# A change to a kernel

A Trainium2 kernel in raw Bass. Each change is traced through the code before it is run; then its result is given, and at the end why.

## The inputs

From the reference program:

~~~python
kernel_name = 'mk_adaln_d1_jaxref_r8_807a4a'
~~~

The reference program's inputs, by name, type and shape:

~~~text
L0_attn_x: float32 [16, 256, 128]
L0_attn_W_Q: float32 [128, 128]
L0_attn_W_K: float32 [128, 128]
L0_attn_W_V: float32 [128, 128]
L0_attn_W_O: float32 [128, 128]
L0_ffn_ln_w: float32 [128]
L0_ffn_Wg: float32 [128, 8]
L0_ffn_bg: float32 [8]
L0_ffn_W1a: float32 [8, 128, 512]
L0_ffn_b1a: float32 [8, 512]
L0_ffn_W1b: float32 [8, 128, 512]
L0_ffn_b1b: float32 [8, 512]
L0_ffn_W2: float32 [8, 512, 128]
L0_ffn_b2: float32 [8, 128]
L0_c: float32 [16, 128]
L0_wmod: float32 [128, 768]
~~~

## The kernel

This version passes the check below. Parts that the changes do not touch are left out, as marked.

~~~python
from contextlib import ExitStack
import numpy as np
import concourse.bass as bass
from concourse import mybir
F32 = mybir.dt.float32
F16 = mybir.dt.float16
BF16 = mybir.dt.bfloat16
I32 = mybir.dt.int32
U32 = mybir.dt.uint32
ALU = mybir.AluOpType
ACT = mybir.ActivationFunctionType
AX = mybir.AxisListType
P = 128
B, S, D = 16, 256, 128
H, DK = 16, 8
E, K, F = 8, 2, 512
NS = S // P
HG = 4
SLOT = P // HG
FB = F // P
TS = 256
NT = (B * S * K + E * (TS - 1)) // TS
EARLY_B = 11
EARLY = -(-(EARLY_B * S * K - E * (TS - 1)) // TS)
REGION = B * S + TS
ROWS = E * REGION + TS
ROWW = D + 4
W_IDX, W_WGT = D, D + 1
NOUT = B * S * K
CHUNK = F // NS
SM_SCALE = float(1.0 / np.sqrt(np.float32(DK)))
EPS_LN = 1e-5
EPS_RMS = float(np.finfo(np.float32).eps)
MASKED = -1e30
ROW = S // 4
NC = S // ROW
PAIRS = 2
# ... lines 38 to 44 left out
AT_CHUNK = {(c, n): FIRST_COL[u] + at for u, unit in enumerate(BY_KEY) for c, n, at in unit}
C_COS, C_SIN, C_E, C_BASE, C_TOK, C_POW, C_EXP, C_J = 0, 8, 24, 32, 40, 44, 48, 50
# ... lines 47 to 49 left out
        self.sem, self.names = sem, names.split()
    def after(self, n, name):
        return times(n, len(self.names), self.names.index(name) + 1)
def times(n, k, c=0):
    if isinstance(n, int):
        return n * k + c
    m, r, unroll = n
    return m * (unroll * k) + (r * k + c)
def plus(n, by):
    if isinstance(n, int):
        return n + by
    m, r, unroll = n
    return m + (r + by) // unroll, (r + by) % unroll, unroll
def due(count):
    return not isinstance(count, int) or count > 0
def build(nc, x_in, wq, wk, wv, wo, ln_w, wg, bg, w1a, b1a, w1b, b1b, w2, b2, c_in, wmod, const32,
          const16, constb, dummy_in, out):
    ctx = ExitStack()
    with ctx:
# ... lines 69 to 72 left out
        def steps(name, names):
            return Steps(sem(name), names)
# ... lines 75 to 98 left out
        we_hi = sb("we_hi", [P, 3, E * F], F16)
        we_lo = sb("we_lo", [P, 3, E * F], F16)
        dummy_sb = sb("dummy_sb", [P, NS, ROWW])
        x_sb = sb("x_sb", [P, B * NS, D])
        wstage = sb("wstage", [P, 2, 3, CHUNK])
        st0 = sb("st0", [P, NS, 6])
        mv = sb("mv", [P, 2, NS, 2])
        ve = sb("ve", [P, 2, NS])
        rstd = sb("rstd", [P, 2, NS])
        xhat0 = sb("xhat0", [P, NS, D])
# ... lines 109 to 137 left out
        chosen = sb("chosen", [P, NS, K, E])
# ... lines 139 to 141 left out
        den = sb("den", [P, NS])
        rank = sb("rank", [P, NS, E])
        filled = sb("filled", [P, E])
        at_e = sb("at_e", [P, NS, K, E])
        pos_f = sb("pos_f", [P, NS, K])
        pos_i = sb("pos_i", [P, 2, NS, K], I32)
        tok = c32[:, C_TOK:C_TOK + K * NS].rearrange("p (k s) -> p k s", s=NS)
        send = sb("send", [P, 2, K, NS, ROWW])
        tab = sb("tab", [P, 8, E + 2])
        tab_i = sb("tab_i", [P, 2, E], I32)
        cmp_j = sb("cmp_j", [P, NT + 1, E + 1])
        tj = sb("tj", [P, 5, NT + 1])
        tile_e = sb("tile_e", [P, NT + 1], I32)
        tile_row = sb("tile_row", [P, NT + 1], I32)
        g_in = sb("g_in", [P, 4, NS, ROWW])
        number_of = sb("number_of", [P, 4, NS], I32)
        weight_of = sb("weight_of", [P, 4, NS])
        xt = sb("xt", [P, 2, 2, TS], F16)
        hh = sb("hh", [P, 2, FB, TS], F16)
        hl = sb("hl", [P, 2, FB, TS], F16)
        yb = sb("yb", [P, 2, NS, D])
        silu_a = sb("silu_a", [P, FB, TS])
        later = qk_tok[:].rearrange("p r s h w -> p (r s h w)").bitcast(F32)
        h32 = later[:, 0:FB * TS].rearrange("p (f t) -> p f t", t=TS)
        y_sb = later[:, FB * TS:FB * TS + 4 * NS * D].rearrange("p (r s d) -> p r s d", s=NS, d=D)
        gb_sb = v_aug[:, 0:2].rearrange("p r c j g w -> p (r c j g w)").rearrange("p (b d) -> p b d", d=D)
        free = we_lo[:].rearrange("p n f -> p (n f)").bitcast(F32)
        def last(start, blocks):
            return free[:, start * NS * D:(start + blocks) * NS * D]
        y_in = last(0, 8).rearrange("p (r s k d) -> p r s k d", s=NS, k=K, d=D)
# ... lines 172 to 174 left out
        banks = [ctx.enter_context(nc.psum_tensor(f"bank{i}", [P, 512], F32)) for i in range(8)]
        row_bank, col_bank = banks[0:2], banks[2:4]
        o_bank, chain_a, chain_b, tail_bank = banks[4:8]
        chain_b16 = chain_b[:].bitcast(F16)
# ... lines 179 to 186 left out
        setup_act = steps("setup_act", "silu w_t b1")
# ... lines 188 to 194 left out
        vecn = steps("vecn", "stats0 stats1 aggr0 aggr1 xhat0 xhat1")
# ... lines 196 to 199 left out
        low_weights = sem("low_weights")
# ... lines 201 to 207 left out
        pool3a = steps("pool3a", "resid")
        pe3b = steps("pe3b", "xn_t logits")
        vec3b = steps("vec3b", "stats0 stats1 aggr0 aggr1 xhat0 xhat1 ms")
        vec_xn = steps("vec_xn", "xn0 xn1")
        logits_ready = sem("logits_ready")
        vec3c = steps("vec3c", "max0 max1 idx0 idx1 chosen member gap")
        act3b = steps("act3b", "sq0 sq1")
        act_xn = steps("act_xn", "xn_t xn_hi")
        gap_exp = sem("gap_exp")
        act_place = steps("act_place", "copy")
# ... lines 218 to 224 stand in the diff
        padded = sem("padded")
        g_arrived = [sem(f"g_arrived{r}") for r in range(4)]
        named = steps("named", "number weight")
        pe_x = sem("pe_x")
        act_x = sem("act_x")
        pe_ab, act_silu, vec_h, act_hh, vec_hl = sem("pe_ab"), sem("act_silu"), sem("vec_h"), sem("act_hh"), sem("vec_hl")
        pe_y, vec_y, act_y = sem("pe_y"), sem("vec_y"), sem("act_y")
        y_sent = [sem(f"y_sent{r}") for r in range(4)]
        y_back = [sem(f"y_back{r}") for r in range(4)]
        pool_sum, vec_gate, vec_res = sem("pool_sum"), sem("vec_gate"), sem("vec_res")
# ... lines 235 to 240 left out
        def norms_of(norm, routing):
            return slice(0 if norm else 1, 2 if routing else 1)
# ... lines 243 to 290 left out
        w2_v = w2.rearrange("e (h c f) d -> e h f c d", h=NS, f=P)
        block = ctx.enter_context(nc.Block())
        @block.sync
        def _(sp):
# ... lines 295 to 307 left out
            for n, b1 in enumerate((b1a, b1b)):
                sp.dma_start(b1_rows[:, n, :], b1.rearrange("e (c f) -> (e c) f", f=P)).then_inc(b1_in_sem, 16)
            sp.dma_start(dummy_sb[:], dummy_in.rearrange("(s p) w -> p s w", p=P)).then_inc(dummy_in_sem, 16)
            sp.wait_ge(init_pool, 1)
            def iteration(i, sending, placing, routing, closing, s2, s1, s0, norm):
                if i == -1:
                    sp.wait_ge(setup_vec.sem, len(setup_vec.names))
                    sp.dma_start(mod_rows, mod_sb[:]).then_inc(mod_out, 16)
                    sp.wait_ge(dummy_in_sem, 16)
                    sp.dma_start(rows[E * REGION:, :].rearrange("(s p) w -> p s w", p=P), dummy_sb[:]).then_inc(dummies_out, 16)
                if i == 0:
                    sp.wait_ge(mod_out, 16)
                if s1:
                    place_max(i + 1, 0)
                if norm:
# ... lines 323 to 329 stand in the diff
                if i == B - 1:
                    sp.wait_ge(early_table.sem, len(early_table.names))
                    sp.wait_ge(sent[0], 64 * ((EARLY_B + 1) // 2))
                    sp.wait_ge(sent[1], 64 * (EARLY_B // 2))
                    for n in range(4):
                        load(tile_number(n))
                if s2:
                    if due(pool3b.after(i - 2, "shifted")):
                        sp.wait_ge(pool3b.sem, pool3b.after(i - 2, "shifted"))
                    sp.dma_start(mod_b[:, i % 2, :], mod_rows[i:i + 1, :].broadcast_to([P, 4 * D])).then_inc(mod_in[i % 2], 16)
# ... lines 340 to 348 left out
            def load(j):
                r = j[1]
                if due(times(plus(j, -4), 1, 1)):
                    sp.wait_ge(pe_x, times(plus(j, -4), 1, 1))
                    sp.nop(nofuse=True)
                    sp.wait_ge(named.sem, named.after(plus(j, -4), "weight"))
                    sp.nop(nofuse=True)
                v = sp.value_load(tile_row[0:1, bass.ds(times(j, 1), 1)], min_val=0, max_val=ROWS - TS)
                sp.dma_start(g_in[:, r, :, :], rows[bass.ds(v, TS), :].rearrange("(s p) w -> p s w", p=P)).then_inc(g_arrived[r], 16)
            def pad_experts():
                ends = [sp.alloc_register(f"end{n}") for n in range(4)]
                for first in range(0, E, 4):
                    sp.load(ends, tab_i[0:1, 0, first:first + 4])
                    for end in ends:
                        v = sp.snap(end, min_val=0, max_val=ROWS - TS)
                        sp.dma_start(rows[bass.ds(v, TS), :].rearrange("(s p) w -> p s w", p=P), dummy_sb[:]).then_inc(padded, 16)
            def place_max(b, half):
                pair = pair_of(b, half)
                sp.wait_ge(max_turned, 2 * b + half + 1)
                for c in range(NC):
                    to = qk_t[2 * SLOT * pair + 3 * DK + c:2 * SLOT * pair + 2 * SLOT:SLOT, b % 3, 0:HG, :]
                    for n in range(2):
                        at = ROW * c + SLOT * n
                        sp.dma_start(to[:, :, at:at + SLOT], nmax_t[SLOT * n + 3 * DK + c:P:ROW, b % 2, pair]).then_inc(max_in[half][b % 2], 16)
# ... lines 373 to 376 left out
            sp.wait_ge(sent[0], 64 * B // 2)
            sp.wait_ge(sent[1], 64 * B // 2)
# ... lines 379 to 383 left out
            back = outs.rearrange("(p b s k) d -> b p s k d", s=NS, p=P, k=K)
            def finish(n):
                m, r, _ = n
                if due(times(plus(n, -4), 1, 1)):
                    sp.wait_ge(pool_sum, times(plus(n, -4), 1, 1))
# ... lines 389 to 393 left out
        def _(pool):
# ... lines 395 to 400 left out
            nc.gpsimd.memset(send[:], 0.0).then_inc(init_pool, 1)
# ... lines 402 to 404 left out
            def send_rows(b, n):
                s, k = n // K, n % K
                pool.wait_ge(vec_place.sem, vec_place.after(b, "pos_i"))
                pool.wait_ge(act_place.sem, act_place.after(b, "copy"))
                pool.nop(nofuse=True)
                pool.indirect_dma_start(out=rows, out_offset=bass.IndirectOffsetOnAxis(ap=pos_i[:, b % 2, s, k:k + 1], axis=0),
                                        in_=send[:, b % 2, k, s, :], in_offset=None).then_inc(sent[b % 2], 16)
            def iteration(i, sending, placing, routing, closing, s2, s1, s0, norm):
                bn, b0, b1, bb, bs, bz = i + 3, i + 2, i + 1, i - 2, i - 3, i - 4
                drained = 3 * (i - B)
                if i == B:
                    name_rows(tile_number(0))
                    name_rows(tile_number(1))
                if i > B:
                    scatter(tile_number(drained - 2))
# ... lines 420 to 426 stand in the diff
                    nc.gpsimd.tensor_tensor(xs, xs, gated[:], ALU.add).then_inc(pool3a.sem, 1)
                if sending:
                    send_rows(bz, 0)
                if placing:
                    pool.wait_ge(act_xn.sem, act_xn.after(bs, "xn_hi"))
                    words = send[:, bs % 2, 0, :, 0:D].bitcast(F16)
                    nc.gpsimd.tensor_tensor(words[:, :, D:2 * D], xn[:], words[:, :, 0:D], ALU.subtract).then_inc(low_xn, 1)
                if norm or routing:
                    norms = norms_of(norm, routing)
                    pool.wait_ge(var_ready, i + 4)
                    nc.gpsimd.tensor_tensor(rstd[:, norms], ve[:, norms], power[:, norms], ALU.pow).then_inc(rstd_ready, 1)
# ... lines 438 to 442 left out
                if routing:
                    par = bb % 2
                    pool.wait_ge(vec3b.sem, vec3b.after(bb, "xhat1"))
                    nc.gpsimd.tensor_tensor(h_s[:], xhat3[:], mod_b[:, par, 2 * D:3 * D].unsqueeze(1).broadcast_to([P, NS, D]), ALU.mult).then_inc(pool3b.sem, 1)
                    pool.wait_ge(pool3b.sem, pool3b.after(bb, "scaled"))
                    nc.gpsimd.tensor_tensor(h_m[:], h_s[:], mod_b[:, par, D:2 * D].unsqueeze(1).broadcast_to([P, NS, D]), ALU.add).then_inc(pool3b.sem, 1)
# ... lines 449 to 455 left out
                if placing and i >= B:
                    pool.wait_ge(vec3c.sem, vec3c.after(bs, "gap"))
# ... lines 458 to 469 left out
            def add_turned(b, s):
                pool.wait_ge(vec0.sem, vec0.after(b, f"sin{s}"))
                nc.gpsimd.tensor_tensor(turned[:, s], turn_c[:, s], turn_s[:, s], ALU.add).then_inc(pool0.sem, 1)
            def low_queries(b, s):
                slots = qk_tok[:, b % 2, s].rearrange("p h (c w) -> p h c w", w=DK)
                pool.wait_ge(vec0.sem, vec0.after(b, f"hi{s}"))
                nc.gpsimd.tensor_tensor(slots[:, 0:H, 1, :], turned[:, s, 0:H], slots[:, 0:H, 0, :], ALU.subtract).then_inc(pool0.sem, 1)
            def low_keys(b, s):
                slots = qk_tok[:, b % 2, s].rearrange("p h (c w) -> p h c w", w=DK)
                pool.wait_ge(act0.sem, act0.after(b, f"khi{s}"))
                nc.gpsimd.tensor_tensor(slots[:, H:, 2, :], turned[:, s, H:], slots[:, H:, 0, :], ALU.subtract).then_inc(pool0.sem, 1)
            def name_rows(j):
                m, r, _ = j
                pool.wait_ge(g_arrived[r], times((m, 0, 1), 16, 16))
                if due(times((m, 0, 1), 32)):
                    pool.wait_ge(y_sent[r], times((m, 0, 1), 32))
                pool.nop(nofuse=True)
                nc.gpsimd.tensor_copy(number_of[:, r], g_in[:, r, :, W_IDX].bitcast(I32)).then_inc(named.sem, 1)
                nc.gpsimd.tensor_copy(weight_of[:, r], g_in[:, r, :, W_WGT]).then_inc(named.sem, 1)
            def scatter(j, more=True):
                r = j[1]
                if more:
                    name_rows(plus(j, 2))
# ... lines 493 to 503 left out
            def finish(n):
                m, r, _ = n
                pool.wait_ge(y_back[r], times((m, 0, 1), 16, 16))
                if due(times(plus(n, -4), 1, 1)):
                    pool.wait_ge(vec_gate, times(plus(n, -4), 1, 1))
                nc.gpsimd.tensor_tensor(ysum[:, r], y_in[:, r, :, 0, :], y_in[:, r, :, 1, :], ALU.add).then_inc(pool_sum, 1)
            in_fours(pool, 0, B, finish)
        @block.scalar
        def _(act):
# ... lines 513 to 521 left out
            nc.scalar.activation(w_t[:], banks[2][:].rearrange("p (n d) -> p n d", d=D), ACT.Copy).then_inc(setup_act.sem, 1)
            act.wait_ge(setup_vec.sem, 2)
            act.wait_ge(init_pool, 4)
            def iteration(i, sending, placing, routing, closing, s2, s1, s0, norm):
                b0, b1, ba, bb, bs = i + 2, i + 1, i - 1, i - 2, i - 3
# ... lines 527 to 529 left out
                if i == -1:
                    act.wait_ge(setup_pe.sem, 4)
                    nc.scalar.activation(b1_sb[:], o_bank[:, 0:2 * E * FB].rearrange("p (n c) -> p n c", n=2), ACT.Copy).then_inc(setup_act.sem, 1)
                for k in range(NK):
                    if i >= B:
                        tile_step(*tile_of(i, k))
                    if s2:
                        act.wait_ge(cols_ready, NK * i + k + 1)
                        if due(HG * (2 * i + k // 6 - 1)):
# ... lines 539 to 541 left out
                    if closing:
                        if k == 5:
                            act.wait_ge(probs_used, HG * 2 * (ba + 1))
                            nc.scalar.activation(o_t[:, ba % 2], o_bank[:].rearrange("p (g t) -> p g t", t=S), ACT.Copy).then_inc(group_saved, 1)
                        if k == 11:
                            act.wait_ge(pe3a.sem, pe3a.after(ba, "on_t"))
                            nc.scalar.activation(on_sb[:], tail_bank[:, 0:S], ACT.Copy).then_inc(act3a.sem, 1)
                    if placing:
                        if k == 3:
                            act.wait_ge(pe3b.sem, pe3b.after(bs, "xn_t"))
                            nc.scalar.activation(xn_t[:], tail_bank[:, 0:S], ACT.Copy).then_inc(act_xn.sem, 1)
                            if due(64 * (bs // 2)):
                                act.wait_ge(sent[bs % 2], 64 * (bs // 2))
                            nc.scalar.activation(send[:, bs % 2, 0, :, 0:D].bitcast(F16)[:, :, 0:D], xn[:], ACT.Copy).then_inc(act_xn.sem, 1)
                        if k == 7:
                            act.wait_ge(low_xn, bs + 1)
                            nc.scalar.activation(send[:, bs % 2, 1, :, 0:D].bitcast(F16), send[:, bs % 2, 0, :, 0:D].bitcast(F16), ACT.Copy).then_inc(act_place.sem, 1)
                        if k == 9 and i < B:
                            act.wait_ge(vec3c.sem, vec3c.after(bs, "gap"))
# ... lines 561 to 565 left out
                    if s1 and k == 1:
                        act.wait_ge(later_turned, b1 + 1)
                        if due(b1 - 2):
                            act.wait_ge(cols_ready, NK * (b1 - 2))
                        nc.scalar.activation(qk_t[:, b1 % 3, :, P:], chain_b16.rearrange("p (j t) -> p j t", t=P), ACT.Copy).then_inc(later_saved, 1)
                    if s0:
# ... lines 572 to 574 left out
                        if k == 8:
                            act.wait_ge(wstage_in[b0 % 2], 48 * (b0 // 2 + 1))
                            nc.scalar.activation(we_hi[:, :, CHUNK * b0:CHUNK * b0 + CHUNK], wstage[:, b0 % 2], ACT.Copy).then_inc(act0.sem, 1)
                        if k == 5:
                            act.wait_ge(v_ready, 2 * (b0 + 1))
                            if due(2 * HG * (b0 - 2)):
                                act.wait_ge(probs_used, 2 * HG * (b0 - 2))
                            for n in range(2):
                                rows_n = slice(ROW * n, ROW * n + ROW)
                                nc.scalar.activation(v_aug[rows_n, b0 % 3, :, :, :, 2 * DK * n:2 * DK * n + DK], tail_bank[rows_n, 0:S].rearrange("p (c j g w) -> p c j g w", j=HG, g=PAIRS, w=DK), ACT.Copy).then_inc(act0.sem, 1)
                        if k in (6, 7):
                            t = (6, 7).index(k)
                            act.wait_ge(pool0.sem, pool0.after(b0, f"turn{t}"))
                            slots = qk_tok[:, b0 % 2, t].rearrange("p h (c w) -> p h c w", w=DK)
                            nc.scalar.activation(slots[:, H:, 0:2, :], turned[:, t, H:].unsqueeze(2).broadcast_to([P, H, 2, DK]), ACT.Copy).then_inc(act0.sem, 1)
                        if k == 10:
                            act.wait_ge(pe0.sem, pe0.after(b0, "t0"))
                            if due(b0 - 2):
                                act.wait_ge(cols_ready, NK * (b0 - 2))
                            nc.scalar.activation(qk_t[:, b0 % 3, :, 0:P], chain_b16.rearrange("p (j t) -> p j t", t=P), ACT.Copy).then_inc(act0.sem, 1)
                if i == B - 1:
                    save_x(tile_number(0))
            def save_x(j):
# ... lines 598 to 604 stand in the diff
                    act.wait_ge(pe_y, times(plus(j, -2), 1, 1))
                nc.scalar.activation(hh[:, j[1] % 2, f], h32[:, f], ACT.Copy).then_inc(act_hh, 1)
            def weigh(j):
                r = j[1]
                if due(times((j[0], 0, 1), 32)):
                    act.wait_ge(y_sent[r], times((j[0], 0, 1), 32))
                act.wait_ge(vec_y, times(j, 1, 1))
                act.wait_ge(named.sem, named.after(j, "weight"))
                for s in range(NS):
                    nc.scalar.activation(y_sb[:, r, s], yb[:, r % 2, s], ACT.Copy, scale=weight_of[:, r, s:s + 1]).then_inc(act_y, 1)
            known_experts, read_next_experts, read_first_experts = experts_of(act)
            def tile_step(j, f, more=True):
                e = known_experts(j)[0]
                act.wait_ge(pe_ab, times(j, FB, f + 1))
                if due(times(plus(j, -1), FB, f + 1)):
                    act.wait_ge(vec_h, times(plus(j, -1), FB, f + 1))
                nc.scalar.activation(silu_a[:, f], banks[f][:, 0:TS], ACT.Silu, bias=b1_sb[:, 0, bass.ds(e * FB + f, 1)]).then_inc(act_silu, 1)
                if f == 1 and more:
                    save_x(plus(j, 1))
                if f == 2 and due(times(plus(j, -1), 1)):
                    weigh(plus(j, -2))
# ... lines 626 to 647 left out
        def _(vec):
# ... lines 649 to 656 left out
            def moments(b, vecs, st, mv):
                vec.wait_ge(vecs.sem, vecs.after(b, "stats1"))
                vec.nop(nofuse=True)
                for s in range(NS):
                    nc.vector.bn_aggr(mv[:, s], st[:, s]).then_inc(vecs.sem, 1)
            def variance(i, norm, routing):
                norms = norms_of(norm, routing)
                if norm:
                    vec.wait_ge(vecn.sem, vecn.after(i + 3, "aggr1"))
                if routing:
                    vec.wait_ge(vec3b.sem, vec3b.after(i - 2, "aggr1"))
                nc.vector.scalar_tensor_tensor(out=ve[:, norms], in0=mv[:, norms, :, 1], scalar=EPS_LN, in1=mv[:, norms, :, 1], op0=ALU.add, op1=ALU.max).then_inc(var_ready, 1)
            def normed(i, b, vecs, mv, rstd, xhat):
                vec.wait_ge(rstd_ready, i + 4)
                for s in range(NS):
                    nc.vector.tensor_scalar(xhat[:, s], x_sb[:, NS * b + s, :],
                                            mv[:, s, 0:1], rstd[:, s:s + 1], ALU.subtract, ALU.mult).then_inc(vecs.sem, 1)
# ... lines 674 to 690 left out
            def max_of(b, u):
# ... lines 692 to 694 left out
                if u == 0 and due(b):
# ... lines 696 to 698 left out
            def turn_max(b, half):
                vec.wait_ge(max_ready, NQ * b + LAST_QUERY[half] + 1)
                if due(b // 2):
# ... lines 702 to 711 left out
            def gate_out(b):
                par = b % 2
                vec.wait_ge(pe_wo, b + 1)
                vec.wait_ge(mod_in[par], 16 * (b // 2 + 1))
                nc.vector.tensor_tensor(gated[:], tail_bank[:, 0:S].rearrange("p (s d) -> p s d", d=D),
                                        mod_b[:, par, 0:D].unsqueeze(1).broadcast_to([P, NS, D]), ALU.mult).then_inc(gated_ready, 1)
            def mean_square(b):
                vec.wait_ge(act3b.sem, act3b.after(b, "sq1"))
                nc.vector.tensor_scalar(ms[:], ssum[:], 1.0 / D, EPS_RMS, ALU.mult, ALU.add).then_inc(vec3b.sem, 1)
# ... lines 721 to 724 left out
            def route(b, part):
                if part == 0:
                    vec.wait_ge(pe3b.sem, pe3b.after(b, "logits"))
                    nc.vector.tensor_tensor(logits[:], chain_a[:, 0:NS * E].rearrange("p (s e) -> p s e", e=E),
                                            bg_sb[:].unsqueeze(1).broadcast_to([P, NS, E]), ALU.add).then_inc(logits_ready, 1)
# ... lines 730 to 738 left out
                if part == 2:
                    vec.wait_ge(vec3c.sem, vec3c.after(b, "idx1"))
                    nc.vector.tensor_tensor(chosen[:], c32[:, C_E:C_E + E].unsqueeze(1).unsqueeze(1).broadcast_to([P, NS, K, E]),
                                            top_i[:, :, 0:K].unsqueeze(3).broadcast_to([P, NS, K, E]), ALU.is_equal).then_inc(vec3c.sem, 1)
                    vec.wait_ge(vec3c.sem, vec3c.after(b, "chosen"))
                    nc.vector.tensor_tensor(member[:], chosen[:, :, 0], chosen[:, :, 1], ALU.add).then_inc(vec3c.sem, 1)
                    nc.vector.tensor_tensor(gap[:], top[:, :, 1], top[:, :, 0], ALU.subtract).then_inc(vec3c.sem, 1)
            def place(b):
                if b == EARLY_B:
                    vec.wait_ge(early_table.sem, early_table.after(0, "count"))
                vec.wait_ge(pe_rank.sem, pe_rank.after(b, "ranks"))
                nc.vector.tensor_tensor(rank[:], chain_a[:, 0:NS * E].rearrange("p (s e) -> p s e", e=E),
# ... lines 751 to 756 stand in the diff
                    vec.wait_ge(gap_exp, b + 1)
                    nc.vector.tensor_scalar(den[:], egap[:], 1.0, None, ALU.add).then_inc(vec_place.sem, 1)
# ... lines 759 to 771 stand in the diff
                bn, b0, b1, ba, bb, bs = i + 3, i + 2, i + 1, i - 1, i - 2, i - 3
                if i == -2:
                    set_up()
                if i == 0:
                    vec.wait_ge(moe_consts_in, 16 * N_MOE_CONST)
                if i == B - 2:
                    count_early()
                if i == B:
                    read_first_experts()
                for k in range(NK):
                    if i >= B:
                        tile_step(*tile_of(i, k))
                    if s1:
                        max_of(b1, k)
                        if k in LAST_QUERY:
                            turn_max(b1, LAST_QUERY.index(k))
                    if norm:
                        if k == 2:
                            if bn == 0:
                                vec.wait_ge(x_in0, 16)
                            if bn == 2:
                                vec.wait_ge(x_in1, 16)
# ... lines 794 to 801 stand in the diff
                        if k == 3:
                            vec.wait_ge(pool3a.sem, pool3a.after(bb, "resid"))
                            statistics(bb, vec3b, st3)
                        if k == 4:
                            moments(bb, vec3b, st3, mv[:, 1])
                        if k == 6:
                            normed(i, bb, vec3b, mv[:, 1], rstd[:, 1], xhat3)
                        if k == 10:
                            mean_square(bb)
                    if (norm or routing) and k == 4:
                        variance(i, norm, routing)
                    if s0:
                        if k in (4, 5):
                            turn(b0, (4, 5).index(k))
                        if k in (6, 7):
# ... lines 817 to 822 stand in the diff
                        if k == 7:
                            route(bs, 0)
                            route(bs, 1)
                        if k == 8:
                            route(bs, 2)
                        if k == (10 if i < B else 11):
                            place(bs)
                    if sending and k < 3:
                        place_rows(i - 4, k)
                    if i == B - 1 and k == 0:
# ... lines 833 to 837 left out
            def set_up():
                vec.wait_ge(setup_pe.sem, 3)
                nc.vector.tensor_scalar(scale_in[:], banks[1][:, B:2 * B], 1.0, None, ALU.add).then_inc(setup_vec.sem, 1)
# ... lines 841 to 852 left out
                for n, g in ((0, 0), (1, 3)):
                    nc.vector.scalar_tensor_tensor(out=gate[:, g], in0=h_s[0:B, n, :], scalar=-1.0, in1=gated[0:B, n, :], op0=ALU.add, op1=ALU.mult).then_inc(setup_vec.sem, 1)
                nc.vector.tensor_scalar(gate[:, 2], gate[:, 2], 1.0, None, ALU.add).then_inc(setup_vec.sem, 1)
                vec.wait_ge(consts_in, 16 * N_CONST)
                nc.vector.tensor_copy(filled[:], c32[:, C_BASE:C_BASE + E]).then_inc(init_vec, 1)
# ... lines 858 to 860 left out
            def count_early():
                nc.vector.memset(tab[:], 0.0).then_inc(early_table.sem, 1)
                vec.wait_ge(early_table.sem, early_table.after(0, "clear"))
                vec.wait_ge(vec_place.sem, vec_place.after(EARLY_B - 1, "filled"))
                nc.vector.tensor_tensor(count[:, each], filled[:], base, ALU.subtract).then_inc(early_table.sem, 1)
            def full_tiles(steps):
# ... lines 867 to 869 left out
                nc.vector.tensor_scalar(tab_i[:, 1], tab_i[:, 1], TS.bit_length() - 1, None, ALU.logical_shift_right).then_inc(steps.sem, 1)
# ... lines 871 to 873 left out
            def passed(steps, first, end):
# ... lines 875 to 879 left out
                nc.vector.tensor_reduce(tj[:, 0, 0:n], cmp_j[:, 0:n], AX.X, ALU.add).then_inc(steps.sem, 1)
            def offsets(steps, first, end):
# ... lines 882 to 885 left out
                nc.vector.tensor_reduce(tj[:, 1, 0:n], cmp_j[:, 0:n], AX.X, ALU.add).then_inc(steps.sem, 1)
            def first_rows(steps, first, end):
                n = end - first
                vec.wait_ge(steps.sem, steps.after(0, "offset"))
                nc.vector.scalar_tensor_tensor(out=tj[:, 2, 0:n], in0=iota[:, 0:n], scalar=float(TS), in1=tj[:, 1, 0:n], op0=ALU.mult, op1=ALU.add).then_inc(steps.sem, 1)
                vec.wait_ge(steps.sem, steps.after(0, "row0"))
                nc.vector.tensor_scalar(tj[:, 3, 0:n], tj[:, 2, 0:n], -float(REGION), float(E * REGION), ALU.add, ALU.min).then_inc(steps.sem, 1)
                vec.wait_ge(steps.sem, steps.after(0, "row"))
                nc.vector.tensor_copy(tile_row[:, first:end], tj[:, 3, 0:n]).then_inc(steps.sem, 1)
            def experts(steps, first, end):
                n = end - first
                vec.wait_ge(steps.sem, steps.after(0, "row_i"))
                nc.vector.tensor_scalar(tj[:, 4, 0:n], tj[:, 0, 0:n], -1.0, float(E - 1), ALU.add, ALU.min).then_inc(steps.sem, 1)
                vec.wait_ge(steps.sem, steps.after(0, "expert"))
                nc.vector.tensor_copy(tile_e[:, first:end], tj[:, 4, 0:n]).then_inc(steps.sem, 1)
            def first_tiles():
# ... lines 902 to 905 left out
                nc.vector.tensor_scalar(weight[:, padded_each], tiles[:, padded_each], -float(TS), float(REGION), ALU.mult, ALU.add).then_inc(steps.sem, 1)
                nc.vector.tensor_tensor_scan(ends[:, padded_each], tiles[:, padded_each], zero[:, padded_each], 0.0, ALU.add, ALU.add).then_inc(steps.sem, 1)
# ... lines 908 to 911 left out
                nc.vector.scalar_tensor_tensor(out=left[:, each], in0=tiles[:, each], scalar=float(EARLY), in1=ends[:, each], op0=ALU.add, op1=ALU.subtract).then_inc(steps.sem, 1)
                vec.wait_ge(steps.sem, steps.after(0, "left"))
                nc.vector.scalar_tensor_tensor(out=done[:, each], in0=left[:, each], scalar=0.0, in1=tiles[:, each], op0=ALU.max, op1=ALU.min).then_inc(steps.sem, 1)
            def last_tiles(k):
                steps = last_table
                if k == 0:
                    vec.wait_ge(early_table.sem, len(early_table.names))
                    vec.wait_ge(vec_place.sem, vec_place.after(B - 1, "filled"))
                    nc.vector.tensor_copy(tab_i[:, 0], filled[:]).then_inc(steps.sem, 1)
                    nc.vector.scalar_tensor_tensor(out=count[:, each], in0=filled[:], scalar=float(TS - 1), in1=base, op0=ALU.add, op1=ALU.subtract).then_inc(steps.sem, 1)
                if k == 1:
                    full_tiles(steps)
                if k == 2:
                    tiles_of(steps)
                    vec.wait_ge(steps.sem, steps.after(0, "tiles"))
                    nc.vector.tensor_tensor(left[:, padded_each], tiles[:, padded_each], done[:, padded_each], ALU.subtract).then_inc(steps.sem, 1)
                if k == 3:
                    vec.wait_ge(steps.sem, steps.after(0, "left"))
                    nc.vector.tensor_tensor_scan(ends[:, padded_each], left[:, padded_each], zero[:, padded_each], 0.0, ALU.add, ALU.add).then_inc(steps.sem, 1)
                    nc.vector.tensor_tensor(net[:, padded_each], done[:, 1:E + 2], done[:, padded_each], ALU.subtract).then_inc(steps.sem, 1)
                    vec.wait_ge(steps.sem, steps.after(0, "next"))
                    nc.vector.tensor_tensor(net[:, padded_each], net[:, padded_each], left[:, padded_each], ALU.subtract).then_inc(steps.sem, 1)
                if k == 4:
                    vec.wait_ge(steps.sem, steps.after(0, "net"))
                    nc.vector.tensor_scalar(weight[:, padded_each], net[:, padded_each], float(TS), float(REGION), ALU.mult, ALU.add).then_inc(steps.sem, 1)
# ... lines 937 to 944 left out
            def low(j, f):
                vec.wait_ge(act_hh, times(j, FB, f + 1))
                nc.vector.tensor_tensor(hl[:, j[1] % 2, f], h32[:, f], hh[:, j[1] % 2, f], ALU.subtract).then_inc(vec_hl, 1)
            known_experts, read_next_experts, read_first_experts = experts_of(vec)
            def tile_step(j, f):
                e, _, before_last = known_experts(j)
                finished = due(times(plus(j, -1), 1))
                if f == 0 and finished:
                    bias_out(plus(j, -2), before_last)
                vec.wait_ge(act_silu, times(j, FB, f + 1))
                if due(times(plus(j, -1), FB, f + 1)):
                    vec.wait_ge(vec_hl, times(plus(j, -1), FB, f + 1))
                nc.vector.scalar_tensor_tensor(out=h32[:, f], in0=banks[f][:, TS:2 * TS], scalar=b1_sb[:, 1, bass.ds(e * FB + f, 1)],
                                               in1=silu_a[:, f], op0=ALU.add, op1=ALU.mult).then_inc(vec_h, 1)
                if f >= 2:
                    low(j, f - 2)
                if f == FB - 1:
                    low(j, FB - 2)
                    low(j, FB - 1)
                    read_next_experts(j)
            def tile(j):
                e, last, _ = known_experts(j)
                for f in range(FB):
                    tile_step(j, f)
                return e, last
            def bias_out(j, e):
# ... lines 971 to 978 stand in the diff
                tile(tile_number(n))
            in_fours(vec, EARLY, NT - 1, tile)
            e, last = tile(tile_number(NT - 1))
            bias_out(tile_number(NT - 2), last)
            bias_out(tile_number(NT - 1), e)
            vec.wait_ge(gb_in, 16)
            def finish(n):
                m, r, _ = n
                vec.wait_ge(pool_sum, times(n, 1, 1))
                nc.vector.tensor_tensor(ygate[:, r], ysum[:, r], gb_sb[:, bass.ds(times(n, 1), 1), :].broadcast_to([P, NS, D]), ALU.mult).then_inc(vec_gate, 1)
                vec.wait_ge(vec_gate, times(n, 1, 1))
                if due(times((m, 0, 1), 16)):
                    vec.wait_ge(out_done[r], times((m, 0, 1), 16))
                nc.vector.tensor_tensor(res[:, r], ygate[:, r], x_sb[:, bass.ds(times(n, NS), NS), :], ALU.add).then_inc(vec_res, 1)
            in_fours(vec, 0, B, finish)
        @block.tensor
        def _(pe):
# ... lines 996 to 1009 left out
            def turn_biases():
                pe.wait_ge(b1_in_sem, 32)
                for n in range(2):
                    t = nc.tensor.transpose(o_bank[:, E * FB * n:E * FB * (n + 1)], b1_rows[:, n, :], ident32[0:E * FB, 0:E * FB])
# ... lines 1014 to 1026 left out
            def turn_tile(b, s):
                tok_q = qk_tok[:, b % 2, s].rearrange("p (j g) w -> p j (g w)", g=HG)
                for j in range(2 * HG):
                    t = nc.tensor.transpose(chain_b16[:, P * j:P * j + P], tok_q[:, j, :], ident16)
                return t
            def scores_by_query(b, u):
# ... lines 1033 to 1038 left out
                if due(NQ * b + u - 1):
# ... lines 1040 to 1051 left out
            def scores_by_key(b, k):
# ... lines 1053 to 1055 left out
                if due(NK * b + k - 1):
                    pe.wait_ge(probs_ready, NK * b + k - 1)
                for m, (c, jn, at) in enumerate(BY_KEY[k % 3]):
                    for n in range(2):
                        at_g = SLOT * (2 * pair + n)
                        group = slice(at_g, at_g + SLOT)
                        mm(col_bank[k % 2][ROW * n:ROW * n + ROW, at:at + S - ROW * c], qk_t[group, b % 3, HG + j0 + jn, ROW * c:ROW * c + ROW],
# ... lines 1063 to 1073 left out
            def values(b, half, chunks):
                pair = pair_of(b, half)
                if half == 0 and due(b):
                    pe.wait_ge(group_saved, b)
                pe.wait_ge(probs_ready, NK * b + 6 * (half + 1))
                for c in chunks:
                    for j in range(HG):
                        at = AT_CHUNK[c, j % 2]
                        t = mm(o_bank[SLOT * j:SLOT * j + SLOT, S * pair + ROW * c:S * pair + S], v_aug[:, b % 3, c, j, pair, :],
                               probs[:, 2 * half + j // 2, at:at + S - ROW * c], start=(half == 0 and c == 0), stop=(c == NC - 1), skip_group_check=True)
                        if c == NC - 1:
                            t.then_inc(probs_used, 1)
            def out_rows(b):
                pe.wait_ge(group_saved, b + 1)
                for s in range(NS):
                    for g in range(PAIRS):
                        at = P * (PAIRS * s + g)
                        t = nc.tensor.transpose(tail_bank[:, at:at + P], o_t[:, b % 2, g, P * s:P * s + P], ident32[:])
# ... lines 1092 to 1099 left out
            def iteration(i, sending, placing, routing, closing, s2, s1, s0, norm):
                b0, b1, ba, bb, bs = i + 2, i + 1, i - 1, i - 2, i - 3
# ... lines 1102 to 1108 left out
                for k in range(NK):
# ... lines 1110 to 1115 left out
                    if s1:
                        scores_by_query(b1, k)
# ... lines 1118 to 1123 left out
                    if s0 and k == 0:
                        pe.wait_ge(vecn.sem, vecn.after(b0, "xhat1"))
                        if due(b0):
                            pe.wait_ge(act0.sem, act0.after(b0 - 1, "h32"))
                        if 0 <= bs - 1 < B:
                            pe.wait_ge(vec_place.sem, vec_place.after(bs - 1, "filled"))
                        for s in range(NS):
                            t = nc.tensor.transpose(chain_a[:, P * s:P * s + P], xhat0[:, s], ident32[:])
                        t.then_inc(pe0.sem, 1)
                    if s1 and k == 0:
                        pe.wait_ge(vec0.sem, vec0.after(b1, "hi1"))
                        pe.wait_ge(pool0.sem, pool0.after(b1, "klo1"))
                        pe.wait_ge(act0.sem, act0.after(b1, "ev0"))
                        turn_tile(b1, 1).then_inc(later_turned, 1)
                    if routing and k == 1:
                        pe.wait_ge(act3a.sem, act3a.after(bb, "on_sb"))
                        for s in range(NS):
                            at = slice(P * s, P * s + P)
                            t = mm(tail_bank[:, at], on_sb[:, at], w_t[:, 3], start=(s == 0), stop=True, skip_group_check=True)
# ... lines 1143 to 1147 left out
                    if s0 and k == 3:
# ... lines 1149 to 1151 left out
                        if due(b0):
                            pe.wait_ge(later_saved, b0)
                        project(b0)
                    if placing and k == 3:
                        if routing:
                            pe.wait_ge(gated_ready, bb + 1)
                        pe.wait_ge(vec_xn.sem, vec_xn.after(bs, "xn1"))
# ... lines 1159 to 1161 left out
                    if s0 and k == 5:
                        if placing:
                            pe.wait_ge(act_xn.sem, act_xn.after(bs, "xn_t"))
# ... lines 1165 to 1167 left out
                    if placing and k == 6:
                        pe.wait_ge(act_xn.sem, act_xn.after(bs, "xn_t"))
# ... lines 1170 to 1182 left out
                    if placing and k == (10 if i < B else 11):
                        pe.wait_ge(logits_ready, bs + 1)
                        ranks(bs)
                    if s0 and k == 10:
                        pe.wait_ge(vec0.sem, vec0.after(b0, "hi0"))
                        pe.wait_ge(pool0.sem, pool0.after(b0, "klo0"))
                        turn_tile(b0, 0).then_inc(pe0.sem, 1)
                    if closing and k == 11:
                        pe.wait_ge(vec3a.sem, vec3a.after(ba, "on"))
                        for s in range(NS):
                            t = nc.tensor.transpose(tail_bank[:, P * s:P * s + P], o_n[:, s], ident32[:])
                        t.then_inc(pe3a.sem, 1)
                if i == B - 1:
                    pe.wait_ge(later_saved, B)
                    turn_rows(tile_number(0))
# ... lines 1198 to 1206 stand in the diff
                        t = nc.tensor.transpose(o[:, TS * h + P * s:TS * h + P * s + P], words[:, D * h:D * h + D], ident16)
                t.then_inc(pe_x, 1)
            known_experts, read_next_experts, read_first_experts = experts_of(pe)
            def tile_step(j, f, more=True):
                e, last, _ = known_experts(j)
                x_hi, x_lo = xt[:, j[1] % 2, 0, :], xt[:, j[1] % 2, 1, :]
                if f == 0:
                    pe.wait_ge(act_x, times(j, 1, 1))
                if due(times(plus(j, -1), FB, f + 1)):
                    pe.wait_ge(vec_h, times(plus(j, -1), FB, f + 1))
                at = bass.ds(e * F + f * P, P)
                for n in range(2):
                    o = banks[f][:, TS * n:TS * n + TS]
                    mm(o, we_hi[:, n, at], x_hi, start=(n == 0), stop=False, skip_group_check=True)
                    mm(o, we_hi[:, n, at], x_lo, start=False, stop=False, skip_group_check=True)
                    t = mm(o, we_lo[:, n, at], x_hi, start=False, stop=True, skip_group_check=True)
                t.then_inc(pe_ab, 1)
                if f == 1 and more:
                    turn_rows(plus(j, 1))
                if f == FB - 1:
                    if due(times(j, 1)):
                        project_out(plus(j, -1), last)
                    read_next_experts(j)
            def tile(j, more=True):
                e = known_experts(j)[0]
                for f in range(FB):
                    tile_step(j, f, more)
                return e
# ... lines 1235 to 1245 stand in the diff
                        o = y[:, D * s:D * s + D]
                        tok_s = slice(P * s, P * s + P)
                        mm(o, hh[:, par, f, tok_s], we_hi[:, 2, at], start=(s == 0 and f == 0), stop=False, skip_group_check=True)
                        mm(o, hh[:, par, f, tok_s], we_lo[:, 2, at], start=False, stop=False, skip_group_check=True)
                        t = mm(o, hl[:, par, f, tok_s], we_hi[:, 2, at], start=False, stop=(f == FB - 1), skip_group_check=True)
                t.then_inc(pe_y, 1)
            pipeline(iteration)
            for n in range(3 * FB, EARLY):
                tile(tile_number(n))
            in_fours(pe, EARLY, NT - 1, tile)
            project_out(tile_number(NT - 1), tile(tile_number(NT - 1), False))
def constants():
# ... lines 1258 to 1267 left out
    for k in range(K):
        for s in range(NS):
            c[:, C_TOK + k * NS + s] = NS * K * B * p + K * s + k
# ... lines 1271 to 1278 left out
    dummy = np.zeros((TS, ROWW), f)
    dummy[:, W_IDX] = (NOUT + np.arange(TS)).astype(np.int32).view(f)
# ... lines 1281 to 1300 left out
~~~

## The check

Each version is built for the chip and then run in the instruction-level simulator with its race detector on. The run must end, and the outputs must be finite and agree with the reference within bounds. A version can fail by a data race, a semaphore race, a deadlock, NaN or inf, wrong values, a read of memory that it has not written, or a refusal by the build. The simulator fills memory that was never written with NaN and refuses most reads of bytes that still belong to an earlier tile.

## Change 1, to the kernel above

~~~diff
--- before.py
+++ after.py
@@ -218,7 +218,7 @@
         pool3b = steps("pool3b", "scaled shifted rms")
         low_xn = sem("low_xn")
         pe_rank = steps("pe_rank", "ranks")
-        vec_place = steps("vec_place", "rank filled den at w1 pos_f tok w2 pos_i")
+        vec_place = steps("vec_place", "tok rank filled den at w1 pos_f w2 pos_i")
         sent = [sem("sent0"), sem("sent1")]
         early_table = steps("early_table", "clear count count_i tiles_i tiles weight sum cmp e part offset row0 row row_i expert expert_i left done")
         last_table = steps("last_table", "ends count count_i tiles_i tiles left sum next net weight cmp e part offset row0 row row_i expert expert_i")
@@ -323,7 +323,7 @@
                     b = i + 3
                     par = b % 2
                     if due(b - 1):
-                        sp.wait_ge(low_weights, b - 1)
+                        sp.wait_ge(low_weights, 3 * (b - 1))
                     sp.dma_start(wstage[:, par, 0, :], w1a_v[b // 2, par]).then_inc(wstage_in[par], 16)
                     sp.dma_start(wstage[:, par, 1, :], w1b_v[b // 2, par]).then_inc(wstage_in[par], 16)
                     sp.dma_start(wstage[:, par, 2, :].rearrange("p (c d) -> p c d", d=D), w2_v[b // 2, par]).then_inc(wstage_in[par], 16)
@@ -420,7 +420,8 @@
                 if s1:
                     at = slice(CHUNK * b1, CHUNK * b1 + CHUNK)
                     pool.wait_ge(act0.sem, act0.after(b1, "w_hi"))
-                    nc.gpsimd.tensor_tensor(we_lo[:, :, at], wstage[:, b1 % 2], we_hi[:, :, at], ALU.subtract).then_inc(low_weights, 1)
+                    for n in range(3):
+                        nc.gpsimd.tensor_tensor(we_lo[:, n, at], wstage[:, b1 % 2, n], we_hi[:, n, at], ALU.subtract).then_inc(low_weights, 1)
                 if routing:
                     pool.wait_ge(gated_ready, bb + 1)
                     xs = x_sb[:, NS * bb:NS * bb + NS, :]
@@ -598,7 +599,7 @@
                 act.wait_ge(pe_x, times(j, 1, 1))
                 if due(times(plus(j, -2), FB, FB)):
                     act.wait_ge(pe_ab, times(plus(j, -2), FB, FB))
-                nc.scalar.activation(xt[:, j[1] % 2], chain_b16[:, 0:2 * TS].rearrange("p (h t) -> p h t", t=TS), ACT.Copy).then_inc(act_x, 1)
+                nc.scalar.activation(xt[:, j[1] % 2], chain_b16[:, 2 * TS * (j[1] % 2):2 * TS * (j[1] % 2) + 2 * TS].rearrange("p (h t) -> p h t", t=TS), ACT.Copy).then_inc(act_x, 1)
             def high(j, f):
                 act.wait_ge(vec_h, times(j, FB, f + 1))
                 if due(times(plus(j, -2), 1, 1)):
@@ -751,6 +752,11 @@
                                         filled[:].unsqueeze(1).broadcast_to([P, NS, E]), ALU.add).then_inc(vec_place.sem, 1)
                 vec.wait_ge(vec_place.sem, vec_place.after(b, "rank"))
                 nc.vector.tensor_tensor(filled[:], filled[:], chain_a[:, NS * E:(NS + 1) * E], ALU.add).then_inc(vec_place.sem, 1)
+            def number_rows(b):
+                if due(b // 2):
+                    vec.wait_ge(sent[b % 2], 64 * (b // 2))
+                nc.vector.scalar_tensor_tensor(out=send[:, b % 2, :, :, W_IDX].bitcast(I32), in0=tok, scalar=float(NS * K * b), in1=tok,
+                                               op0=ALU.add, op1=ALU.max).then_inc(vec_place.sem, 1)
             def place_rows(b, k):
                 to_send = send[:, b % 2]
                 if k == 0:
@@ -759,13 +765,10 @@
                     nc.vector.tensor_tensor(at_e[:], chosen[:], rank[:].unsqueeze(2).broadcast_to([P, NS, K, E]), ALU.mult).then_inc(vec_place.sem, 1)
                 if k == 1:
                     vec.wait_ge(vec_place.sem, vec_place.after(b, "at"))
-                    if due(b // 2):
-                        vec.wait_ge(sent[b % 2], 64 * (b // 2))
                     nc.vector.reciprocal(to_send[:, 0, :, W_WGT], den[:]).then_inc(vec_place.sem, 1)
                     nc.vector.tensor_reduce(pos_f[:], at_e[:], AX.X, ALU.add).then_inc(vec_place.sem, 1)
-                    nc.vector.scalar_tensor_tensor(out=to_send[:, :, :, W_IDX].bitcast(I32), in0=tok, scalar=float(NS * K * b), in1=tok, op0=ALU.add, op1=ALU.max).then_inc(vec_place.sem, 1)
                 if k == 2:
-                    vec.wait_ge(vec_place.sem, vec_place.after(b, "tok"))
+                    vec.wait_ge(vec_place.sem, vec_place.after(b, "pos_f"))
                     nc.vector.tensor_tensor(to_send[:, 1, :, W_WGT], to_send[:, 0, :, W_WGT], egap[:], ALU.mult).then_inc(vec_place.sem, 1)
                     nc.vector.tensor_copy(pos_i[:, b % 2], pos_f[:]).then_inc(vec_place.sem, 1)
             def iteration(i, sending, placing, routing, closing, s2, s1, s0, norm):
@@ -794,8 +797,6 @@
                             statistics(bn, vecn, st0)
                         if k == 3:
                             moments(bn, vecn, st0, mv[:, 0])
-                        if k == 8:
-                            normed(i, bn, vecn, mv[:, 0], rstd[:, 0], xhat0)
                     if routing:
                         if k == 1:
                             gate_out(bb)
@@ -817,6 +818,10 @@
                             high_queries(b0, (6, 7).index(k))
                     if closing and k == 9:
                         divide(ba)
+                    if norm and k == 9:
+                        normed(i, bn, vecn, mv[:, 0], rstd[:, 0], xhat0)
+                    if placing and k == 9:
+                        number_rows(bs)
                     if placing:
                         if k == 0:
                             scale_norm(bs)
@@ -971,8 +976,8 @@
                 vec.wait_ge(pe_y, times(j, 1, 1))
                 if due(times(plus(j, -2), NS, NS)):
                     vec.wait_ge(act_y, times(plus(j, -2), NS, NS))
-                y = o_bank
-                nc.vector.tensor_tensor(yb[:, j[1] % 2], y[:, 0:NS * D].rearrange("p (s d) -> p s d", d=D),
+                y = o_bank[:, NS * D * (j[1] % 2):NS * D * (j[1] % 2) + NS * D]
+                nc.vector.tensor_tensor(yb[:, j[1] % 2], y.rearrange("p (s d) -> p s d", d=D),
                                         b2_sb[:, bass.ds(e, 1), :].broadcast_to([P, NS, D]), ALU.add).then_inc(vec_y, 1)
             pipeline(iteration)
             for n in range(3 * FB, EARLY):
@@ -1198,9 +1203,9 @@
             def turn_rows(j):
                 r = j[1]
                 pe.wait_ge(g_arrived[r], times((j[0], 0, 1), 16, 16))
-                if due(times(plus(j, -1), 1, 1)):
-                    pe.wait_ge(act_x, times(plus(j, -1), 1, 1))
-                o = chain_b16
+                if due(times(plus(j, -2), 1, 1)):
+                    pe.wait_ge(act_x, times(plus(j, -2), 1, 1))
+                o = chain_b16[:, 2 * TS * (r % 2):2 * TS * (r % 2) + 2 * TS]
                 for h in range(2):
                     for s in range(NS):
                         words = g_in[:, r, s, 0:D].bitcast(F16)
@@ -1235,11 +1240,11 @@
             def project_out(j, e):
                 par = j[1] % 2
                 pe.wait_ge(vec_hl, times(j, FB, FB))
-                if due(times(plus(j, -1), 1, 1)):
-                    pe.wait_ge(vec_y, times(plus(j, -1), 1, 1))
+                if due(times(plus(j, -2), 1, 1)):
+                    pe.wait_ge(vec_y, times(plus(j, -2), 1, 1))
                 if is_tile(j, 0):
                     pe.wait_ge(group_saved, B)
-                y = o_bank
+                y = o_bank[:, NS * D * par:NS * D * par + NS * D]
                 for f in range(FB):
                     at = bass.ds(e * F + f * P, P)
                     for s in range(NS):
~~~

### Trace

1. Hunks in order.
- H1: `vec_place` names reordered, `tok` first.
- H2: SP waits `low_weights >= 3 * (b - 1)` before refilling `wstage`.
- H3: the Pool subtract into `we_lo` becomes three instructions, one increment each.
- H4: `save_x` reads half `j[1] % 2` of `chain_b16` (bank 6).
- H5: new `number_rows(b)` writes `send[..., W_IDX]` and carries the `sent` wait.
- H6: `place_rows` loses that wait and that write; `k == 2` waits on `pos_f`.
- H7, H8: `normed` into `xhat0` moves from `k == 8` to `k == 9`; `number_rows(bs)` is called at `k == 9`.
- H9: `bias_out` reads half `j[1] % 2` of `o_bank` (bank 4).
- H10: `turn_rows` writes half `r % 2` of bank 6 and waits `act_x` for tile j-2.
- H11: `project_out` writes half `par` of bank 4 and waits `vec_y` for tile j-2.

2. `vec_place` counts. The vector order for batch b is now `tok` (iteration b+3, k=9), `rank`, `filled` (k=10 or 11), then in iteration b+4 `den`, `at` (k=0), `w1`, `pos_f` (k=1), `w2`, `pos_i` (k=2). That is nine increments in the order of the new string. For b=0, `rank` is 2, `filled` 3, `pos_f` 7, `pos_i` 9. For b=15, `pos_i` is 144. The next `tok` comes at k=9 of iteration b+4, after `pos_i`. The wait on `pos_f` (7) covers `w1` (6), which `w2` reads. `send_rows` waits `pos_i`, which covers `tok`. The names and increments agree.

3. The moved `sent` wait. Does `reciprocal(to_send[:, 0, :, W_WGT], ...)` still come after the sends of batch b-2? `number_rows(b)` waits `sent[b % 2] >= 64 * (b // 2)` on the same vector queue one iteration earlier: b=2 needs 64, b=15 needs 448 on `sent1`. Every later vector write into that slot follows this wait.
Can the earlier wait be met? Batch b-2 has `bz = i - 4`, so it is sent in iteration b+2, and the wait is in iteration b+3. ScalarE waits for the same count at k=3 of iteration b+3. The sends of iteration b+2 depend on vector work of k≤2 of that iteration, as far as `send_rows` shows, so no cycle forms.
The first write of `send` after Pool's `memset`: ScalarE waits `init_pool >= 4`, and the vector engine has waited on `act3b` `sq1` in `mean_square(0)` in iteration 2, before iteration 3. What carries the order is ScalarE's waits on `pool0`, whose increments Pool makes after that `memset`.

4. `low_weights`. Each b1 now gives three increments. SP at b=2 waits 3, which is all of batch 0, the last reader of `wstage[:, 0]`. At b=15 it waits 42, all of batches 0 to 13, and batch 13 last read slot 1. The three instructions touch disjoint `n` and are SBUF-only, which Pool may access. Any other wait on `low_weights` would be in lines left out; none is printed.

5. `normed` moved. It now follows `divide(ba)` at k=9 and precedes `mean_square` at k=10. Its own wait `rstd_ready >= i + 4` goes with it. The order of `vecn` increments is unchanged. PE reads `xhat0` at k=0 of the next iteration behind `vecn.after(b0, "xhat1")`. A later write only adds vector waits ahead of it, so the order against the previous PE read is not weakened.

6. Shapes. `chain_b16` has 1024 F16 columns, and the halves are 0:512 and 512:1024. `o_bank` has 512 F32 columns, and the halves are 0:256 and 256:512. Both slices are in bounds and 4-byte aligned. Both halves lie in one 2 KiB bank over all 128 partitions. The Trainium skill, page "PSUM — Partial Sum Buffer", states that two engines on the same bank and quadrant collide even at disjoint columns, so guarding goes by bank and not by address.

7. Bank 6. Is `turn_rows(j)` ordered after `save_x(j-1)`, which reads the other half of the same bank? The direct wait now names only j-2. For j≥1, `turn_rows(plus(j, 1))` is called at `f == 1` of `tile_step(j)`, and at `f == 0` PE has run `pe.wait_ge(act_x, times(j, 1, 1))`. So `turn_rows(1)` follows `act_x >= 1`, which is `save_x(0)` complete, and `turn_rows(39 - 1)` follows `act_x >= 38`. The next read, `save_x(j+1)`, waits `pe_x`. Tile 0 keeps `pe.wait_ge(later_saved, B)`. The `f == 0` wait closes this one.

8. Bank 4, values. `start=(s == 0 and f == 0)` clears the bits of the whole bank and not the data. The `s == 1` columns then overwrite on first touch. No other group is open, because `project_out(j-1)` was issued in full earlier. The other half's data survives for `bias_out(j-1)`. The sums are right.

9. Bank 4, ordering inside the loop. Is `project_out(j)` ordered after `bias_out(j-1)`? PE calls `project_out(j)` at f=3 of tile j+1. The vector engine calls `bias_out(plus(j, -2))` at f=0 of tile j, so `bias_out(j-1)` is at f=0 of tile j+1. PE's waits there are `vec_hl >= 4j + 4` (end of vector tile j), `vec_h` of tile j, `act_x` for `save_x(j+1)` and, in `turn_rows(j+2)`, again `save_x(j+1)`. `save_x(j+1)` sits at ScalarE's f=1 of tile j, behind only `weigh(j-3)` and `vec_h` of tile j-1. None of these follows `bias_out(j-1)`. For j=1: the old wait was `vec_y >= 1`; the new one has count `times(-1, 1, 1) = 0` and is skipped. PE's 24 matmuls into columns 256:512 are unordered against the vector read of columns 0:256 for tile 0. `bias_out(0)` needs `pe_y >= 1` and the end of vector tile 1, so it may often finish before PE reaches f=3 of tile 2, but no semaphore says so. The same holds for j=20, where `vec_y >= 19` covers `bias_out(18)` only.

10. The tail. NT = (8192 + 2040) // 256 = 39. PE runs `project_out(37)` at f=3 of tile 38 and then `project_out(38)`, which waits `vec_hl >= 156` and `vec_y >= 37`. The vector engine gives `vec_hl` 156 as the last step of tile 38 and then issues `bias_out(37)` at once, whose waits (`pe_y >= 38`, `act_y >= 72`) concern earlier work. `vec_y` is already 37. So PE's writes to columns 0:256 and the vector read of columns 256:512 are released by the same event and overlap in bank 4.

11. Same-half reuse. `project_out(j)` against `bias_out(j-2)` is ordered by `vec_y >= j - 1`, so no byte is overwritten before its read.

12. Weighing. The counts, bounds, space and accumulation steps close, and no cycle was found. One fault remains: the TensorE write and VectorE read of bank 4 that nothing orders, from `project_out(1)` on every schedule, with a near-certain overlap at tile 38. The bytes are disjoint, so a detector working only by address would let it through. The check counts a PSUM bank conflict as a race, so the forecast is a data race on `o_bank`.

Verdict before the run: it fails with a data race (chance of passing: 22 in 100).

### Result

The version failed with a data race.

~~~text
PsumBankConflict: PSUM bank conflict (core 0): DVE READ(bank4) and the earlier PE WRITE(bank4) both use PSUM bank 4, partitions 0-31, and nothing orders them: the earlier instruction is PE instruction #3758 and engine DVE is only synchronized with PE instructions through #3714.
Prior Instruction I-16247 :  PE Matmult out=[dt.float32@bank4_set+384:[[512, 128], [1, 128]]] in=[dt.float16@we_hi_set:R[PE_tmp_16238][[12288, 128], [1, 128]], dt.float16@hl_set+1408:[[2048, 128], [1, 128]]] start_tensor_calc=False stop_tensor_calc=False tile_size=(128, 128) tile_position=(0, 0) 
Current Instruction I-8289 : DVE TensorTensor out=[dt.float32@yb_set:[[512, 128], [1, 256]]] in=[dt.float32@bank4_set:[[512, 128], [1, 256]], dt.float32@b2_sb_set:R[DVE_tmp_8294][[1024, 128], [0, 2], [1, 128]]] op=AluOpType.add  update:S[vec_y]++1
~~~

## Trying a fix

Step 9 found this. `bank4_set+384` and `hl_set+1408` place the PE write at `par` 1, `f` 1, `s` 1 of an odd tile, and the DVE read of columns 0:256 is an even tile's `bias_out`. `project_out` needs its wait on tile j-1 back.

~~~diff
--- before.py
+++ after.py
@@ -1241,6 +1241,6 @@
                 par = j[1] % 2
                 pe.wait_ge(vec_hl, times(j, FB, FB))
-                if due(times(plus(j, -2), 1, 1)):
-                    pe.wait_ge(vec_y, times(plus(j, -2), 1, 1))
+                if due(times(plus(j, -1), 1, 1)):
+                    pe.wait_ge(vec_y, times(plus(j, -1), 1, 1))
                 if is_tile(j, 0):
                     pe.wait_ge(group_saved, B)
~~~

The wait `vec_y >= j` puts each `project_out(j)` after `bias_out(j-1)`, the tail at tile 38 included, and the halves of bank 4 stay. The earlier version had the same wait, so no new cycle arises. Bank 6 keeps its order through the `act_x` wait at `f == 0`. The remaining risk is a left-out wait on `low_weights`, likely still ordered by later Pool increments, or another fault hidden so far. Chance of passing: 87 in 100.

The patched version passed the check.

The run confirms that `vec_y` for tile j-1 orders bank 4; the patched version was not run on a chip. The patch cures the fault. It gives up the overlap that bank 4's halves were meant to allow: they stay, but PE again waits out the other half's read. The split of bank 6 passed with the rest and was not run alone. The forecast's `low_weights` risk was a guess at left-out lines.

## Why change 1 failed

The deciding rule comes from the Trainium skill, page "PSUM — Partial Sum Buffer": two engines collide in one bank and quadrant even at disjoint columns. Before the change, `plus(j, -1)` in the `vec_y` wait protected bank 4; with the `pe_y` wait, writes and reads alternate. By that page, an overlap on a chip raises `PSUM_COLLISION` and mostly gives the reader wrong data (not run).

The trace in hindsight. The forecast was right. Step 9 decided it, with step 6's bank rule.

Step 9 has two false phrases. "in `turn_rows(j+2)`, again `save_x(j+1)`": the changed wait is `plus(j, -2)`, so it covers `save_x(j)`. "behind only `weigh(j-3)` and `vec_h`": `save_x` also waits `pe_x` and `pe_ab`. Neither alters the finding. Step 9's list of PE's waits also leaves out `g_arrived` in `turn_rows(j+2)`; the result shows that it does not order the pair.

Step 10's pair, an even write and an odd read, is not the reported one; the restored wait orders it too. Its "last step" and "at once" pass over the call `read_next_experts(j)`, which the vector engine's `tile_step` makes after `low(j, FB - 1)`. The result settles step 12's doubt: for two engines in PSUM the detector goes by bank and quadrant, not by address. Steps 3 (`init_pool`), 4 (other `low_weights` waits) and 9 (ScalarE's remaining lines) rested on left-out lines. The patched version keeps the other hunks, step 7's bank 6 split among them, and passed.

To carry over. When a change double-buffers inside one PSUM bank by column halves and relaxes the writer's wait from tile j-1 to j-2, check that some semaphore still orders each TensorE write against the other engine's read of the other half. Disjoint columns of one bank and quadrant do not separate two engines.
